# A change to a kernel

A Trainium2 kernel in raw Bass. Each change is traced through the code before it is run; then its result is given, and at the end why.

## The kernel

This version passes the check below. Parts that the changes do not touch are left out, as marked.

~~~python
from contextlib import ExitStack
import concourse.bass as bass
from concourse import mybir
ALU = mybir.AluOpType
ACT = mybir.ActivationFunctionType
# ... lines 6 to 11 stand in the diff
LN_EPS = 1e-5
Q_EPS = 1e-8
ROUND_POS = 2.0 ** 23
UNIT = 2.0 ** -24
# ... lines 16 to 28 stand in the diff
    eng.wait_ge(sem, count)
def build(nc, x, ctx_in, w1, b1, w2, b2, out):
    NB, S, D = x.shape
    F = w1.shape[0]
    NI = S // P
    KD = D // P
    NF = F // P
# ... lines 36 to 52 stand in the diff
    w1_rows = w1.rearrange("(c p) d -> p c d", p=P)
# ... lines 54 to 60 stand in the diff
            return es.enter_context(nc.sbuf_tensor(name, shape, dt))
        def sem(name):
            return es.enter_context(nc.semaphore(name))
        xq = sb("xq", [P, NB * KD * S], F16)
        arena = xq[:, :].bitcast(F32)
        o = NF * D + NF * D // 2
        rs = [arena[:, o + n * ROW:o + (n + 1) * ROW].rearrange("p (i d) -> p i d", i=NI) for n in range(2)]
# ... lines 68 to 72 left out
        w1T = sb("w1T", [P, KD, F], F16)
        w2T = sb("w2T", [P, NF, D], F16)
        ident = sb("ident", [P, P])
        ident_b = sb("ident_b", [P, P], F16)
        ones = sb("ones", [P, P])
        diag = sb("diag", [P, P])
# ... lines 79 to 92 left out
        qa = zrow
        qb = sb("qb", [P, NU])
        minus_round = sb("minus_round", [P, 1])
        wmax = [sb("wmax1", [P, NF]), sb("wmax2", [P, KD])]
        sw = [sb("sw1", [P, NF]), sb("sw2", [P, KD])]
        isw = [sb("isw1", [P, NF]), sb("isw2", [P, KD])]
        brow = sb("brow", [NF, P])
        brow2 = sb("brow2", [KD, P])
# ... lines 101 to 106 stand in the diff
        is2 = sb("is2", [P, 1])
        cmax = sb("cmax", [P, 6])
        cs1 = sb("cs1", [P, NF])
        bq1 = sb("bq1", [P, NF])
        hm = sb("hm", [P, 3, NF])
        hs = sb("hs", [P, NF])
        hb = sb("hb", [P, NF])
        cs2 = sb("cs2", [P, KD])
        bq2 = sb("bq2", [P, KD])
# ... lines 116 to 129 stand in the diff
        w_stage = [arena[:, 0:NF * D], work[:, 0:4 * ROW]]
        w_int_rows = arena[:, NF * D:NF * D + NF * D // 2].bitcast(F16)
        decays, impulse = xt[XS - 1][:, 0, :], xt[XS - 1][:, 1, :]
        ps = es.enter_context(nc.psum_tensor("ps", [P, 8, BANK], F32))
# ... lines 134 to 151 left out
        x2_stored = [sem(f"x2_stored{n}") for n in range(XS)]
# ... lines 153 to 156 left out
        w_int = sem("w_int")
        w_turned = sem("w_turned")
        w_kept = sem("w_kept")
        b_turned = sem("b_turned")
        b_kept = sem("b_kept")
# ... lines 162 to 168 stand in the diff
        hid_ready = sem("hid_ready")
# ... lines 170 to 188 stand in the diff
        def batches(eng, step, peeled=0):
            for j in range(STRAIGHT):
                step(j, j % XS, j // XS)
            with eng.Fori(AHEAD, NG - peeled) as g:
                for n in range(XS):
# ... lines 194 to 210 stand in the diff
            eng.dma_start(ct[n], ctx_rows[bass.ds(j, 1)].rearrange("b p i d -> (b p) i d")).then_inc(ctx_loaded[n], 16)
        def weight_halves(j):
            at = {1: (0, 0), 2: (0, 1), 5: (1, 0), 6: (1, 1)}.get(j) if isinstance(j, int) else None
# ... lines 214 to 230 stand in the diff
                if isinstance(j, int) and j == XS - 1:
                    sp.wait_ge(dve_step, 1)
                if not is_first(j, XS):
                    sp.wait_ge(x2_stored[n], g * 16)
                sp.dma_start(xt[n], x_rows[bass.ds(j, 1)].rearrange("b p i d -> (b p) i d")).then_inc(x_loaded[n], 16)
                for w, h in weight_halves(j):
                    rows = (NF, KD)[w]
# ... lines 238 to 240 left out
                if isinstance(j, int) and j == 2:
                    sp.dma_start(brow[:, :], b1_rows).then_inc(b_loaded, 16)
                    sp.dma_start(brow2[:, :], b2_rows).then_inc(b_loaded, 16)
                if not is_first(j, 2):
                    store_x2(j - 2, (n - 2) % XS)
            batches(sp, phase_a)
# ... lines 247 to 298 stand in the diff
            gp.memset(half[:, :], 0.5)
            gp.memset(per_row[:, :], 1.0 / D)
            gp.memset(eps[:, :], LN_EPS)
            gp.memset(ones[:, :], 1.0)
# ... lines 303 to 308 left out
            gp.memset(ident_b[:, :], 0.0).then_inc(gp_step, 1)
            gp.wait_ge(gp_step, 1)
            for m, w in ((impulse, S), (ident[:, :], P), (ident_b[:, :], P)):
                last = gp.affine_select(out=m, in_=m, compare_op=ALU.not_equal, fill=1.0, base=0,
                                        pattern=[[-1, w]], channel_multiplier=1)
            last.then_inc(consts_ready, 1)
            def row_stats(pw, st, mean, done, base):
# ... lines 316 to 320 left out
                gp.tensor_tensor(t[2], me, mo, ALU.subtract).then_inc(done, 1)
                gp.wait_ge(done, base + 1)
                gp.tensor_tensor(mean, t[0], half[:, 0:n], ALU.mult)
                gp.tensor_tensor(t[3], t[1], per_row[:, 0:n], ALU.mult)
                gp.tensor_tensor(t[4], t[2], half[:, 0:n], ALU.mult).then_inc(done, 1)
                gp.wait_ge(done, base + 2)
                gp.tensor_tensor(t[5], t[3], eps[:, 0:n], ALU.add)
                gp.tensor_tensor(t[6], t[4], t[4], ALU.mult).then_inc(done, 1)
                gp.wait_ge(done, base + 3)
                gp.tensor_tensor(t[7], t[5], t[6], ALU.add).then_inc(done, 1)
# ... lines 331 to 342 left out
            def round_weights(w, k):
# ... lines 344 to 346 left out
                for c in range(rows):
                    row = quarter.rearrange("p (c d) -> p c d", c=rows)[:, c, :]
                    last = gp.tensor_scalar(row, row, isw[w][:, k * rows + c:k * rows + c + 1], ROUND_ANY, ALU.mult, ALU.add)
                last.then_inc(w_rounded, 1)
# ... lines 351 to 365 left out
        def _(act):
            def tile_stats(j, n, g):
                for m, i in enumerate(range(NI - ACT_TILES, NI)):
                    at = j * (2 * ACT_TILES) + 2 * m
                    if m == 0:
                        act.wait_ge(x_loaded[n], (g + 1) * 16)
                    wait_count(act, act_step, at)
                    mean = st1[:, n, i, 1:2]
                    act.activation(unused, xt[n][:, i, :], ACT.Copy, scale=1.0 / D, accum_out=mean).then_inc(act_step, 1)
                    act.wait_ge(act_step, at + 1)
                    act.activation(st1[:, n, i, 4:5], mean, ACT.Copy)
                    last = act.activation(unused, xt[n][:, i, :], ACT.Square, bias=mean, scale=-1.0, accum_out=st1[:, n, i, 2:3])
                    last.then_inc(act_step, 1)
            def scale_scan(j, n):
                act.wait_ge(stats1_ready, j + 1)
                for i in range(NI):
                    act.wait_ge(scan_ready, j * NI + i + 1)
                    wait_count(act, x2_done, (j - 2) * NI + i + 1)
                    act.activation(rs[n % 2][:, i, :], ps[:, i, :], ACT.Copy, scale=rstd1[:, n, i:i + 1]).then_inc(scan_scaled, 1)
            def int_weights(w, k):
# ... lines 386 to 389 left out
                act.activation(w_int_rows[:, span], w_stage[w][:, span], ACT.Identity, bias=minus_round[:, 0:1]).then_inc(w_int, 1)
            def keep_weights(w, k):
                if (w, k) == (0, 0):
                    act.wait_ge(b_turned, 1)
                    act.activation(b1c[:, :], ps[:, 7, 0:NF], ACT.Copy)
                    act.activation(b2c[:, :], ps[:, 7, NF:NF + KD], ACT.Copy).then_inc(b_kept, 1)
                for h in range(2):
                    act.wait_ge(w_turned, 8 * w + 2 * k + h + 1)
                    bank = ps[:, 4 + (2 * k + h) % 4, :].bitcast(F16)
                    if w == 0:
                        act.activation(w1T[:, 2 * h:2 * h + 2, k * 4 * P:(k + 1) * 4 * P], bank.rearrange("p (a f) -> p a f", a=2),
                                       ACT.Copy).then_inc(w_kept, 1)
                    else:
                        act.activation(w2T[:, 8 * h:8 * h + 8, k * P:(k + 1) * P], bank.rearrange("p (a f) -> p a f", a=8),
                                       ACT.Copy).then_inc(w_kept, 1)
# ... lines 405 to 422 left out
                            keep_weights(w, k)
            batches(act, phase_a, peeled=1)
            scale_scan(NB - 1, XS - 1)
            for k in range(2, 4):
# ... lines 427 to 478 stand in the diff
            def link(ins):
                chained[0] += 1
                ins.then_inc(dve_step, 1)
                dve.wait_ge(dve_step, chained[0])
            dve.wait_ge(consts_ready, 1)
            link(dve.tensor_tensor_scan(decay_mat, decays, impulse, 0.0, ALU.mult, ALU.add))
            def weight_scales(w, h):
# ... lines 486 to 491 left out
                dve.reciprocal(isw[w][:, part], sw[w][:, part]).then_inc(w_scale, 1)
            def make_x2(j, n):
                dve.wait_ge(stats1_ready, j + 1)
                def product(i):
                    dve.wait_ge(scan_scaled, j * NI + i + 1)
                    dve.scalar_tensor_tensor(rs[n % 2][:, i, :], xt[n][:, i, :], mean1[:, n, i:i + 1], rs[n % 2][:, i, :],
                                             ALU.subtract, ALU.mult).then_inc(prod_done, 1)
# ... lines 499 to 501 left out
                def add(i):
# ... lines 503 to 521 left out
            def phase_a(j, n, g):
                dve.wait_ge(x_loaded[n], (g + 1) * 16)
                for i in range(NI - ACT_TILES):
                    last = dve.bn_stats(st1[:, n, i, :], xt[n][:, i, :])
                last.then_inc(stats1_in, 1)
                if not is_first(j):
                    make_x2(j - 1, (n - 1) % XS)
                for w, h in weight_halves(j):
                    weight_scales(w, h)
            batches(dve, phase_a)
            make_x2(NB - 1, XS - 1)
# ... lines 533 to 539 stand in the diff
                link(dve.reciprocal(t[0], cs))
                link(dve.tensor_tensor(t[1], b, t[0], ALU.mult))
                link(dve.tensor_scalar(t[2], t[1], -ROUND_POS, ROUND_POS, ALU.max, ALU.min))
                link(dve.tensor_scalar(t[3], t[2], 0.0, ROUND_POS, ALU.max, ALU.add))
                link(dve.tensor_scalar(t[4], t[3], ROUND_POS, None, ALU.subtract))
                link(dve.tensor_scalar(t[5], t[2], 0.0, ROUND_POS, ALU.min, ALU.subtract))
# ... lines 546 to 550 left out
            dve.wait_ge(stats2_ready, NB)
            link(dve.tensor_tensor(zrow[:, :], zrow[:, :], rstd2[:, :], ALU.mult))
            link(dve.tensor_reduce(cmax[:, 0:1], zrow[:, :], AX.X, ALU.max))
            over_partitions(cmax[:, 0:1], 1)
            link(dve.tensor_scalar(s1[:, :], cmax[:, 1:2], Q_EPS, 1.0 / 255.0, ALU.max, ALU.mult))
            link(dve.reciprocal(is1[:, :], s1[:, :]))
            link(dve.tensor_scalar(qa[:, :], rstd2[:, :], is1[:, 0:1], UNIT, ALU.mult, ALU.mult))
            dve.scalar_tensor_tensor(qb[:, :], mean2[:, :], -1.0, qa[:, :], ALU.mult, ALU.mult).then_inc(q_scales, 1)
            link(dve.tensor_scalar(cs1[:, :], sw[0][:, :], s1[:, 0:1], None, ALU.mult))
# ... lines 560 to 599 stand in the diff
            link(dve.tensor_reduce(cmax[:, 2:3], hm[:, 2, :], AX.X, ALU.max))
            link(dve.tensor_scalar(cmax[:, 3:4], cmax[:, 2:3], 0.0, None, ALU.max))
            over_partitions(cmax[:, 3:4], 2)
            link(dve.tensor_scalar(s2[:, :], cmax[:, 1:2], Q_EPS, 1.0 / 255.0, ALU.max, ALU.mult))
# ... lines 604 to 609 stand in the diff
                for k in range(KD):
                    dve.tensor_scalar(diag_cs[:, k * P:(k + 1) * P], ident[:, :], cs2[:, k:k + 1], PER_UNIT, ALU.mult, ALU.mult)
                    last = dve.tensor_scalar(diag_bq[:, k * P:(k + 1) * P], ident[:, :], bq2[:, k:k + 1], None, ALU.mult)
# ... lines 613 to 648 stand in the diff
                pe.wait_ge(w_int, 4 * w + k + 1)
                if (w, k) == (0, 0):
                    pe.wait_ge(b_loaded, 32)
                    pe.transpose(ps[:, 7, 0:NF], brow[:, :], ident[0:NF, 0:NF])
                    pe.transpose(ps[:, 7, NF:NF + KD], brow2[:, :], ident[0:KD, 0:KD]).then_inc(b_turned, 1)
                    pe.wait_ge(b_kept, 1)
                for h in range(2):
                    wait_count(pe, w_kept, 8 * w + 2 * k + h - 3)
                    bank = ps[:, 4 + (2 * k + h) % 4, :].bitcast(F16)
                    for n in range(8):
                        if w == 0:
                            at = k * 4 * D + (n % 4) * D + (2 * h + n // 4) * P
                        else:
                            at = k * F + (8 * h + n) * P
                        last = pe.transpose(bank[:, n * P:(n + 1) * P], w_int_rows[:, at:at + P], ident_b[:, :])
                    last.then_inc(w_turned, 1)
            def phase_a(j, n, g):
# ... lines 666 to 668 left out
                for i in range(NI):
                    wait_count(pe, scan_scaled, (j - 1) * NI + i + 1)
                    for k in range(i + 1):
                        last = pe.matmul(ps[:, i, :], decay_mat[:, (i - k) * P:(i - k + 1) * P], ct[n][:, k, :],
                                         start=(k == 0), stop=(k == i))
                    last.then_inc(scan_ready, 1)
                if isinstance(j, int):
                    for w, k in weight_quarters(j - 2):
                        if w == 0:
                            turn_weights(w, k)
            batches(pe, phase_a)
            for k in range(4):
# ... lines 681 to 782 stand in the diff
    import concourse.bacc as _bacc
    from concourse import mybir as _mybir
    from concourse.bass_utils import run_bass_kernel_spmd as _run
    nc = _bacc.Bacc("TRN2", target_bir_lowering=False, num_devices=1)
# ... lines 787 to 796 left out
~~~

## The check

Each version is built for the chip and then run in the instruction-level simulator with its race detector on. The run must end, and the outputs must be finite and agree with the reference within bounds. A version can fail by a data race, a semaphore race, a deadlock, NaN or inf, wrong values, a read of memory that it has not written, or a refusal by the build. The simulator fills memory that was never written with NaN and refuses most reads of bytes that still belong to an earlier tile.

## Change 1, to the kernel above

~~~diff
--- before.py
+++ after.py
@@ -6,6 +6,7 @@
 AX = mybir.AxisListType
 F32 = mybir.dt.float32
 F16 = mybir.dt.float16
+U16 = mybir.dt.uint16
 P = 128
 BANK = 512
 DECAY = 0.9
@@ -16,13 +17,18 @@
 PER_UNIT = 2.0 ** 24
 ROUND_ANY = 1.5 * 2.0 ** 23
 XS = 4
-HQ = 8
-HB = 4
-KEPT = 6
-NK = 3
 ACT_TILES = 2
-TURN_AT, KEEP_AT = 2, 3
 AHEAD = 2
+RECOMPUTED = (3, 9, 15, 21, 27)
+HELD = 2
+NXQ = 3
+NKEEP = 8
+NPAIR = 3
+NTURN = 3
+HQ = 12
+EDGE = 4
+EARLY = 4
+FRESH_AT = {2: (6, 9), 3: (5, 8, 11), 4: (5, 7, 9, 11)}
 def wait_count(eng, sem, count):
     if isinstance(count, int) and count <= 0:
         return
@@ -36,17 +42,32 @@
     NU = NB * NI
     ROW = NI * D
     NP2 = NF // 2
-    NC = NF - 2 * KEPT
-    def spread_over(n, k):
-        return [(q + 1) * k // n > q * k // n for q in range(n)]
-    kept_b = spread_over(NP2, KEPT)
-    searched = [q for q in range(NP2) if not kept_b[q]]
-    kept_at = [q for q in range(NP2) if kept_b[q]]
-    order_b = [(NC // 2 + sum(kept_b[:q])) if kept_b[q] else q - sum(kept_b[:q]) for q in range(NP2)]
-    kept_c = spread_over(NF, 2 * KEPT)
-    order_c = [(NC + sum(kept_c[:q])) if kept_c[q] else q - sum(kept_c[:q]) for q in range(NF)]
-    place_c = {f: q for q, f in enumerate(order_c)}
-    assert D == BANK and S == BANK and NI == KD == 4 and NF % HQ == 0 and NB % XS == 0
+    held = list(range(NB - HELD, NB))
+    stored = [b for b in range(NB) if b not in held and b not in RECOMPUTED]
+    passing = [b for b in range(NB) if b not in RECOMPUTED]
+    copied = stored + held
+    per_group = len(stored) // len(RECOMPUTED)
+    NLOAD = len(stored) * NP2
+    assert per_group * len(RECOMPUTED) == len(stored)
+    turns_c = list(held)
+    for g, r in enumerate(RECOMPUTED):
+        turns_c += stored[g * per_group:(g + 1) * per_group] + [r]
+    fresh_in = {}
+    for g in range(len(RECOMPUTED)):
+        left = NF - (EARLY if g == 0 else 0)
+        for m in range(per_group):
+            at = HELD + g * (per_group + 1) + m
+            many = left // (per_group - m)
+            fresh_in[at] = (g, NF - left, many)
+            left -= many
+    def xq_slot(b):
+        if b in RECOMPUTED:
+            return NXQ + RECOMPUTED.index(b)
+        return passing.index(b) % NXQ
+    def copy_index(b, q):
+        return copied.index(b) * NP2 + q
+    direct = [(b, q) for b in range(NB) for q in range(NP2) if b in RECOMPUTED or (b, q) == (NB - 1, NP2 - 1)]
+    assert D == BANK and S == BANK and NI == KD == 4 and NB % XS == 0
     x_rows = x.rearrange("b (i p) d -> b p i d", p=P)
     ctx_rows = ctx_in.rearrange("b (i p) d -> b p i d", p=P)
     out_rows = out.rearrange("b (i p) d -> b p i d", p=P)
@@ -54,7 +75,7 @@
     w2_rows = w2.rearrange("(k p) f -> p k f", p=P)
     b1_rows = b1.rearrange("(c p) -> c p", p=P)
     b2_rows = b2.rearrange("(k p) -> k p", p=P)
-    h_dram = nc.dram_tensor("hidden_scratch", [NB, KEPT, P, 2 * S], F32, kind="Internal").ap()
+    h_dram = nc.dram_tensor("hidden_scratch", [len(stored), NP2, P, 2 * S], F32, kind="Internal").ap()
     x2_dram = nc.dram_tensor("x2_scratch", [NB, P, ROW], F32, kind="Internal").ap()
     with ExitStack() as es:
         def sb(name, shape, dt=F32):
@@ -101,6 +122,7 @@
         b1c = sb("b1c", [P, NF])
         b2c = sb("b2c", [P, KD])
         rb = sb("rb", [P, 10, NF])
+        hs_int, hb_int = wmax[0], isw[0]
         s1 = sb("s1", [P, 1])
         is1 = sb("is1", [P, 1])
         s2 = sb("s2", [P, 1])
@@ -116,14 +138,25 @@
         cs2_bc = sb("cs2_bc", [P, D])
         bq2_bc = sb("bq2_bc", [P, D])
         work = sb("work", [P, 4 * ROW + 2 * D])
-        x2t = [work[:, n * ROW:(n + 1) * ROW].rearrange("p (i d) -> p i d", i=NI) for n in range(2)]
+        slots_at = [0, ROW, 2 * ROW + ROW // 2]
+        x2t = [work[:, at:at + ROW].rearrange("p (i d) -> p i d", i=NI) for at in slots_at]
+        x2c = x2t
         qi = work[:, 2 * ROW:2 * ROW + ROW // 2].bitcast(F16).rearrange("p (i d) -> p i d", i=NI)
-        hkeep = [work[:, 2 * ROW + (n + 1) * 2 * S:2 * ROW + (n + 2) * 2 * S].rearrange("p (n t) -> p n t", n=2) for n in range(NK)]
         hmax = work[:, 4 * ROW:4 * ROW + NB * NF]
-        x2c = work[:, 0:ROW].rearrange("p (i d) -> p i d", i=NI)
-        hload = [work[:, at:at + 2 * S].rearrange("p (n t) -> p n t", n=2) for at in (ROW, ROW + 2 * S, 4 * ROW)]
-        ot = work[:, 2 * ROW:3 * ROW].rearrange("p (i d) -> p i d", i=NI)
-        hq = work[:, 3 * ROW:3 * ROW + HQ * S // 2].bitcast(F16).rearrange("p (n t) -> p n t", n=HQ)
+        ot = work[:, 2 * ROW:2 * ROW + 2 * D].rearrange("p (i d) -> p i d", i=2)
+        PAIR = 2 * S
+        o = NF * D
+        hkeep = [arena[:, o + n * PAIR:o + (n + 1) * PAIR].rearrange("p (n t) -> p n t", n=2) for n in range(NKEEP)]
+        o += NKEEP * PAIR
+        hheld = [arena[:, o + n * PAIR:o + (n + 1) * PAIR].rearrange("p (n t) -> p n t", n=2) for n in range(HELD * NP2)]
+        late_at = o
+        hload = hkeep + hheld[2:]
+        NRING = len(hload)
+        hq = [xq[:, n * S:(n + 1) * S] for n in range(HQ)]
+        o = 3 * ROW + ROW // 2
+        fresh_hq = [work[:, o + n * (S // 2):o + (n + 1) * (S // 2)].bitcast(F16) for n in range(8)]
+        o = late_at
+        fresh_hq += [arena[:, o + n * (S // 2):o + (n + 1) * (S // 2)].bitcast(F16) for n in range(NF - 8)]
         decay_mat = work[:, 4 * ROW:4 * ROW + S]
         diag_cs, diag_bq = ot[:, 0, :], ot[:, 1, :]
         unused = work[:, 4 * ROW + S:4 * ROW + S + D]
@@ -162,7 +195,7 @@
         diag_ready = sem("diag_ready")
         spread_ready = sem("spread_ready")
         q_scales = sem("q_scales")
-        x2_loaded = [sem(f"x2_loaded{n}") for n in range(2)]
+        x2_loaded = [sem(f"x2_loaded{n}") for n in range(3)]
         x_scaled = sem("x_scaled")
         x_turned = sem("x_turned")
         xq_kept = sem("xq_kept")
@@ -170,19 +203,21 @@
         sums_maxed = sem("sums_maxed")
         kept_maxed = sem("kept_maxed")
         h_scales = sem("h_scales")
-        h_ready = sem("h_ready")
+        fresh_ready = sem("fresh_ready")
+        fresh_scaled = sem("fresh_scaled")
         h_scaled = sem("h_scaled")
         acc_ready = sem("acc_ready")
         acc_read = sem("acc_read")
         out_scales = sem("out_scales")
         hq_used = sem("hq_used")
         h_copied = sem("h_copied")
-        h_stored = [sem(f"h_stored{n}") for n in range(NK)]
-        h_loaded = [sem(f"h_loaded{n}") for n in range(NK)]
-        x2c_loaded = sem("x2c_loaded")
+        h_stored = [sem(f"h_stored{n}") for n in range(NKEEP)]
+        h_loaded = [sem(f"h_loaded{n}") for n in range(NRING)]
+        x2c_loaded = [sem(f"x2c_loaded{n}") for n in range(3)]
         bias_added = sem("bias_added")
         out_ready = sem("out_ready")
-        out_stored = sem("out_stored")
+        out_stored = [sem(f"out_stored{n}") for n in range(3)]
+        tail_stored = sem("tail_stored")
         NG = NB // XS
         STRAIGHT = AHEAD * XS
         block = es.enter_context(nc.Block())
@@ -194,17 +229,6 @@
                     step(g * XS + n, n, g)
             for j in range(NB - peeled * XS, NB):
                 step(j, j % XS, j // XS)
-        def pairs(eng, step, straight=1):
-            for t in range(2 * straight):
-                step(t, t % 2, t // 2)
-            with eng.Fori(straight, NB // 2) as g:
-                for n in range(2):
-                    step(g * 2 + n, n, g)
-        def singles(eng, step, straight=1):
-            for b in range(straight):
-                step(b)
-            with eng.Fori(straight, NB) as b:
-                step(b)
         def is_first(j, n=1):
             return isinstance(j, int) and j < n
         def load_ctx(eng, j, n):
@@ -214,17 +238,35 @@
             return [at] if at else []
         def weight_quarters(j):
             return [(w, 2 * h + n) for w, h in weight_halves(j - 1) for n in range(2)] if isinstance(j, int) else []
-        def tp_banks(n):
-            return ps[:, 4 + 2 * n:6 + 2 * n, :].rearrange("p n e -> p (n e)").bitcast(F16)
+        tp_banks = ps[:, 6:8, :].rearrange("p n e -> p (n e)").bitcast(F16)
+        def pair_banks(b, q):
+            bank = 2 * ((b * NP2 + q) % NPAIR)
+            return ps[:, bank:bank + 2, :]
+        def xq_rows(b, k):
+            at = xq_slot(b) * (KD * S) + k * S
+            return xq[:, at:at + S]
+        def direct_count(b, q):
+            return direct.index((b, q)) + 1
+        def fresh_bank(c):
+            return ps[:, 2 + c % 4, :]
+        def acc_bank(i):
+            return ps[:, (0, 1, 6, 7)[i], :]
+        ring_turns = [s for s, b in enumerate(turns_c) if b not in RECOMPUTED]
+        def ring_place(c):
+            return ring_turns[c // NF], c % NF
+        def ring_chunk(s, q):
+            return ring_turns.index(s) * NF + q
+        def all_stored_here(eng, done):
+            for n in range(XS):
+                eng.wait_ge(done[n], 16 * NG)
         @block.sync
         def _(sp):
             def store_x2(j, n):
                 sp.wait_ge(x2_done, (j + 1) * NI)
                 sp.dma_start(x2_dram[bass.ds(j, 1)].rearrange("b p m -> (b p) m"),
                              xt[n].rearrange("p i d -> p (i d)")).then_inc(x2_stored[n], 16)
-            def load_x2(t, n):
-                sp.dma_start(x2t[n].rearrange("p i d -> p (i d)"),
-                             x2_dram[bass.ds(t, 1)].rearrange("b p m -> (b p) m")).then_inc(x2_loaded[n], 16)
+            def load_x2(t):
+                sp.dma_start(x2t[t % 3].rearrange("p i d -> p (i d)"), x2_dram[t]).then_inc(x2_loaded[t % 3], 16)
             def phase_a(j, n, g):
                 if is_first(j):
                     load_ctx(sp, 0, 0)
@@ -247,52 +289,28 @@
             store_x2(NB - 2, XS - 2)
             store_x2(NB - 1, XS - 1)
             sp.wait_ge(w_int, 8)
-            for t in range(2):
-                load_x2(t, t)
-            for n in range(XS):
-                sp.wait_ge(x2_stored[n], 16 * NG)
-            def store_kept(b, k):
-                sp.wait_ge(h_copied, b * KEPT + k + 1)
-                sp.dma_start(h_dram[bass.ds(b, 1), k].rearrange("b p m -> (b p) m"),
-                             hkeep[k % NK].rearrange("p n t -> p (n t)")).then_inc(h_stored[k % NK], 16)
-            def phase_b(t, n, g):
-                if not is_first(t, 2):
-                    sp.wait_ge(x_scaled, t - 1)
-                    load_x2(t, n)
-                if not is_first(t, 3):
-                    for k in range(KEPT):
-                        store_kept(t - 3, k)
-            pairs(sp, phase_b, straight=2)
-            for b in range(NB - 3, NB):
-                for k in range(KEPT):
-                    store_kept(b, k)
-            for n in range(NK):
-                sp.wait_ge(h_stored[n], 16 * NB * KEPT // NK)
-            sp.wait_ge(h_scales, 1)
-            def load_kept(b, k):
-                if k >= NK:
-                    sp.wait_ge(h_scaled, b * NF + place_c[NC + 2 * (k - NK) + 1] + 1)
+            for t in range(3):
+                load_x2(t)
+            for n, b in enumerate(stored):
+                for q in range(NP2):
+                    c = copy_index(b, q)
+                    sp.wait_ge(h_copied, c + 1)
+                    sp.dma_start(h_dram[n, q], hkeep[c % NKEEP].rearrange("p n t -> p (n t)")).then_inc(h_stored[c % NKEEP], 16)
+            for n in range(NKEEP):
+                sp.wait_ge(h_stored[n], 16 * (NLOAD // NKEEP))
+            for c in range(NLOAD):
+                if c < NKEEP:
+                    sp.wait_ge(kept_maxed, NLOAD)
                 else:
-                    wait_count(sp, h_scaled, (b - 1) * NF + place_c[NC + 2 * (k - NK + KEPT) + 1] + 1)
-                sp.dma_start(hload[k % NK].rearrange("p n t -> p (n t)"),
-                             h_dram[bass.ds(b, 1), k].rearrange("b p m -> (b p) m")).then_inc(h_loaded[k % NK], 16)
-            def store_out(b):
-                sp.wait_ge(out_ready, (b + 1) * NI)
-                sp.dma_start(out_rows[bass.ds(b, 1)].rearrange("b p i d -> (b p) i d"), x2c).then_inc(out_stored, 16)
-            def phase_c(b):
-                for k in range(KEPT - 1):
-                    load_kept(b, k)
-                if not is_first(b):
-                    store_out(b - 1)
-                load_kept(b, KEPT - 1)
-                wait_count(sp, out_stored, b * 16)
-                sp.dma_start(x2c.rearrange("p i d -> p (i d)"),
-                             x2_dram[bass.ds(b, 1)].rearrange("b p m -> (b p) m")).then_inc(x2c_loaded, 16)
-            singles(sp, phase_c)
+                    sp.wait_ge(h_scaled, 2 * (c - NKEEP + 2 + 1))
+                sp.dma_start(hload[c % NRING].rearrange("p n t -> p (n t)"), h_dram[c // NP2, c % NP2]).then_inc(h_loaded[c % NRING], 16)
+            last = len(turns_c) - 1
             for i in range(NI):
-                sp.wait_ge(out_ready, (NB - 1) * NI + i + 1)
-                sp.dma_start(out_rows[NB - 1, :, i, :], x2c[:, i, :]).then_inc(out_stored, 16)
-            sp.wait_ge(out_stored, 16 * (NB - 1 + NI))
+                sp.wait_ge(out_ready, last * NI + i + 1)
+                sp.dma_start(out_rows[turns_c[last], :, i, :], x2c[last % 3][:, i, :]).then_inc(tail_stored, 16)
+            sp.wait_ge(tail_stored, 16 * NI)
+            for n in range(3):
+                sp.wait_ge(out_stored[n], 16 * len([m for m in range(last) if m % 3 == n]))
         @block.gpsimd
         def _(gp):
             gp.memset(minus_round[:, :], -ROUND_ANY)
@@ -427,52 +445,83 @@
                 int_weights(1, k)
             for k in range(4):
                 keep_weights(1, k)
-            def keep_sums(b, places):
-                for q in places:
-                    if kept_b[q]:
-                        k = order_b[q] - NC // 2
-                        act.wait_ge(hid_ready, b * NP2 + q + 1)
-                        if k >= NK or not is_first(b):
-                            act.wait_ge(kept_maxed, b * KEPT + k - NK + 1)
-                            act.wait_ge(h_stored[k % NK], b * (16 * KEPT // NK) + 16 * (k // NK))
-                        act.activation(hkeep[k % NK], ps[:, 2 * (q % 2):2 * (q % 2) + 2, :], ACT.Copy).then_inc(h_copied, 1)
-            def phase_b(t, n, g):
+            def keep_sums(b, q):
+                if b in RECOMPUTED:
+                    return
+                c = copy_index(b, q)
+                act.wait_ge(hid_ready, b * NP2 + q + 1)
+                if b in held:
+                    if c == NLOAD:
+                        all_stored_here(act, x2_stored)
+                    into = hheld[c - NLOAD]
+                else:
+                    if c >= NKEEP:
+                        act.wait_ge(kept_maxed, c - NKEEP + 1)
+                        act.wait_ge(h_stored[c % NKEEP], 16 * (c // NKEEP))
+                    into = hkeep[c % NKEEP]
+                act.activation(into, pair_banks(b, q), ACT.Copy).then_inc(h_copied, 1)
+            def quantize(t, i):
+                if i == 0:
+                    act.wait_ge(x2_loaded[t % 3], 16 * (t // 3 + 1))
+                    wait_count(act, x_turned, t)
+                act.activation(qi[:, i, :], x2t[t % 3][:, i, :], ACT.Relu, bias=qb[:, t * NI + i:t * NI + i + 1],
+                               scale=qa[:, t * NI + i:t * NI + i + 1]).then_inc(x_scaled, 1)
+            def load_x2(t):
+                act.wait_ge(x_scaled, (t - 2) * NI)
+                act.wait_ge(x2_stored[t % XS], 16 * (t // XS + 1))
+                act.dma_start(x2t[t % 3].rearrange("p i d -> p (i d)"), x2_dram[t]).then_inc(x2_loaded[t % 3], 16)
+            act.wait_ge(q_scales, 1)
+            for t in range(NB + 2):
                 for i in range(NI):
-                    if not is_first(t, 2):
-                        keep_sums(t - 2, range(i * NP2 // NI, (i + 1) * NP2 // NI))
-                    if i == 0:
-                        act.wait_ge(x2_loaded[n], (g + 1) * 16)
-                    if i == 0 and is_first(t):
-                        act.wait_ge(q_scales, 1)
-                    if i == 0:
-                        wait_count(act, x_turned, t)
-                    u = t * NI + i
-                    last = act.activation(qi[:, i, :], x2t[n][:, i, :], ACT.Relu, bias=qb[:, bass.ds(u, 1)], scale=qa[:, bass.ds(u, 1)])
-                last.then_inc(x_scaled, 1)
-            pairs(act, phase_b, straight=2)
-            keep_sums(NB - 2, range(NP2))
-            keep_sums(NB - 1, range(NP2))
+                    if t >= 2:
+                        keep_sums(t - 2, 2 * i)
+                        keep_sums(t - 2, 2 * i + 1)
+                    if t < NB:
+                        quantize(t, i)
+                    if i == 1 and 1 <= t and t + 2 < NB:
+                        load_x2(t + 2)
+            def load_x2c(s):
+                act.wait_ge(out_stored[s % 3], 16 * (s // 3))
+                act.dma_start(x2c[s % 3].rearrange("p i d -> p (i d)"), x2_dram[turns_c[s]]).then_inc(x2c_loaded[s % 3], 16)
+            def store_out(s):
+                act.wait_ge(out_ready, (s + 1) * NI)
+                act.dma_start(out_rows[turns_c[s]], x2c[s % 3]).then_inc(out_stored[s % 3], 16)
+            def passed(c):
+                if c < HQ:
+                    return -1
+                s, q = ring_place(c - HQ)
+                return s * NF + q
+            act.wait_ge(x_scaled, (NB - 2) * NI)
+            act.dma_start(x2c[2].rearrange("p i d -> p (i d)"), x2_dram[turns_c[2]]).then_inc(x2c_loaded[2], 16)
             act.wait_ge(h_scales, 1)
-            def phase_c(b):
-                for q, f in enumerate(order_c):
-                    if is_first(b) and q == 0:
-                        for n in range(NK):
-                            act.wait_ge(h_stored[n], 16 * NB * KEPT // NK)
-                    if q < HQ - 1:
-                        wait_count(act, hq_used, (b - 1) * (NF - 1) + q + HQ + 1)
-                    elif q == HQ - 1:
-                        wait_count(act, acc_ready, b * NI)
+            next_out, out_at, next_x2 = 0, 0, 3
+            for c in range(len(copied) * NF):
+                s, q = ring_place(c)
+                pair = c // 2
+                if c >= HQ:
+                    at, place = ring_place(c - HQ)
+                    if place == NF - 1:
+                        act.wait_ge(acc_ready, (at + 1) * NI)
                     else:
-                        act.wait_ge(hq_used, b * (NF - 1) + q - HQ + 1)
-                    if kept_c[q]:
-                        k, half_of = divmod(f - NC, 2)
-                        act.wait_ge(h_loaded[k % NK], b * (16 * KEPT // NK) + 16 * (k // NK + 1))
-                        src = hload[k % NK][:, half_of, :]
-                    else:
-                        act.wait_ge(h_ready, b * NC + f + 1)
-                        src = ps[:, f % HB, :]
-                    act.activation(hq[:, q % HQ, :], src, ACT.Relu, bias=hb[:, f:f + 1], scale=hs[:, f:f + 1]).then_inc(h_scaled, 1)
-            singles(act, phase_c)
+                        act.wait_ge(hq_used, (c - HQ) // NF * (NF - 1) + place + 1)
+                if pair < HELD * NP2:
+                    src = hheld[pair]
+                else:
+                    n = pair - HELD * NP2
+                    if c % 2 == 0:
+                        act.wait_ge(h_loaded[n % NRING], 16 * (n // NRING + 1))
+                    src = hload[n % NRING]
+                act.activation(hq[c % HQ], src[:, c % 2, :], ACT.Relu, bias=hb[:, q:q + 1], scale=hs[:, q:q + 1]).then_inc(h_scaled, 1)
+                if next_out < len(turns_c) - 1 and passed(c) >= NF * (next_out + 1) + 8:
+                    store_out(next_out)
+                    next_out, out_at = next_out + 1, passed(c)
+                if next_x2 < min(len(turns_c), next_out + 3) and passed(c) >= max(out_at + 7, NF * (next_x2 - 1) - 2):
+                    load_x2c(next_x2)
+                    next_x2 += 1
+            for m in range(next_out, len(turns_c) - 1):
+                store_out(m)
+            for m in range(next_x2, len(turns_c)):
+                load_x2c(m)
         @block.vector
         def _(dve):
             chained = [0]
@@ -533,7 +582,7 @@
             def over_partitions(col, spread):
                 dve.tensor_scalar(diag[:, :], ident[:, :], col, None, ALU.mult).then_inc(diag_ready, 1)
                 dve.wait_ge(spread_ready, spread)
-                link(dve.tensor_reduce(cmax[:, 1:2], ps[:, 4, 0:P], AX.X, ALU.max))
+                link(dve.tensor_reduce(cmax[:, 1:2], ps[:, 7, 0:P], AX.X, ALU.max))
             def round_bias(b, cs, bq):
                 w = b.shape[1]
                 t = [rb[:, k, 0:w] for k in range(10)]
@@ -560,40 +609,30 @@
             dve.wait_ge(b_kept, 1)
             round_bias(b1c[:, :], cs1[:, :], bq1[:, :])
             def max_sums(b, q):
-                dve.wait_ge(hid_ready, b * NP2 + q + 1)
-                dve.tensor_reduce(hmax[:, bass.ds(b * NF + 2 * order_b[q], 2)], ps[:, 2 * (q % 2):2 * (q % 2) + 2, :],
-                                  AX.X, ALU.max).then_inc(sums_maxed, 1)
-            def max_kept(b, q):
-                k = kept_at.index(q)
-                dve.wait_ge(h_copied, b * KEPT + k + 1)
-                dve.tensor_reduce(hmax[:, bass.ds(b * NF + 2 * order_b[q], 2)], hkeep[k % NK], AX.X, ALU.max).then_inc(kept_maxed, 1)
-            def keep_xq(b, n):
-                if is_first(b):
-                    for m in range(XS):
-                        dve.wait_ge(x2_stored[m], 16 * NG)
+                if (b, q) in direct:
+                    dve.wait_ge(hid_ready, b * NP2 + q + 1)
+                    src, done = pair_banks(b, q), sums_maxed
+                else:
+                    c = copy_index(b, q)
+                    dve.wait_ge(h_copied, c + 1)
+                    src, done = hheld[c - NLOAD] if b in held else hkeep[c % NKEEP], kept_maxed
+                dve.tensor_reduce(hmax[:, b * NF + 2 * q:b * NF + 2 * q + 2], src, AX.X, ALU.max).then_inc(done, 1)
+            def keep_xq(b):
                 dve.wait_ge(x_turned, b + 1)
-                dve.tensor_copy(xq[:, bass.ds(b * (KD * S), KD * S)], tp_banks(n)).then_inc(xq_kept, 1)
-            def max_pairs(b, places):
-                for q in places:
-                    if not kept_b[q]:
-                        max_sums(b, q)
-                    if q >= 1 and kept_b[q - 1]:
-                        max_kept(b, q - 1)
-                    elif q == 0 and not is_first(b):
-                        max_kept(b - 1, NP2 - 1)
-            def phase_b(t, n, g):
-                if not is_first(t, 2):
-                    max_pairs(t - 2, range(KEEP_AT))
-                if not is_first(t):
-                    keep_xq(t - 1, 1 - n)
-                if not is_first(t, 2):
-                    max_pairs(t - 2, range(KEEP_AT, NP2))
-            pairs(dve, phase_b, straight=2)
-            phase_b(NB, 0, NB // 2)
-            max_pairs(NB - 1, range(NP2))
-            max_kept(NB - 1, NP2 - 1)
-            dve.wait_ge(sums_maxed, NB * (NP2 - KEPT))
-            dve.wait_ge(kept_maxed, NB * KEPT)
+                if b == 0:
+                    dve.wait_ge(w_int, 8)
+                if b >= 1:
+                    dve.wait_ge(hid_ready, (b - 1) * NP2)
+                at = xq_slot(b) * (KD * S)
+                dve.tensor_copy(xq[:, at:at + KD * S], tp_banks).then_inc(xq_kept, 1)
+            keep_xq(0)
+            for b in range(NB):
+                for q in range(NP2):
+                    if q == 2 and b + 1 < NB:
+                        keep_xq(b + 1)
+                    max_sums(b, q)
+            dve.wait_ge(sums_maxed, len(direct))
+            dve.wait_ge(kept_maxed, len(copied) * NP2 - 1)
             link(dve.tensor_reduce(hm[:, 0, :], hmax.rearrange("p (b f) -> p f b", f=NF), AX.X, ALU.max))
             link(dve.scalar_tensor_tensor(hm[:, 1, :], hm[:, 0, :], PER_UNIT, cs1[:, :], ALU.mult, ALU.mult))
             link(dve.tensor_tensor(hm[:, 2, :], hm[:, 1, :], bq1[:, :], ALU.add))
@@ -604,6 +643,8 @@
             link(dve.reciprocal(is2[:, :], s2[:, :]))
             dve.tensor_scalar(hs[:, :], cs1[:, :], is2[:, 0:1], None, ALU.mult)
             dve.tensor_scalar(hb[:, :], bq1[:, :], is2[:, 0:1], UNIT, ALU.mult, ALU.mult).then_inc(h_scales, 1)
+            link(dve.tensor_scalar(hs_int[:, :], cs1[:, :], is2[:, 0:1], PER_UNIT, ALU.mult, ALU.mult))
+            link(dve.tensor_scalar(hb_int[:, :], bq1[:, :], is2[:, 0:1], None, ALU.mult))
             def output_scales():
                 link(dve.tensor_scalar(cs2[:, :], sw[1][:, :], s2[:, 0:1], None, ALU.mult))
                 round_bias(b2c[:, :], cs2[:, :], bq2[:, :])
@@ -613,36 +654,53 @@
                 last.then_inc(diag_ready, 1)
             def keep_output_scales():
                 dve.wait_ge(spread_ready, 3)
-                dve.tensor_copy(cs2_bc[:, :], ps[:, 5, :])
-                dve.tensor_copy(bq2_bc[:, :], ps[:, 6, :]).then_inc(out_scales, 1)
-            def scale_out(b, tiles=range(NI)):
-                for i in tiles:
-                    dve.wait_ge(acc_ready, b * NI + i + 1)
-                    wait_count(dve, out_ready, (b - 1) * NI + i + 1)
-                    dve.tensor_tensor(ot[:, i, :], ps[:, 4 + i, :], cs2_bc[:, :], ALU.mult).then_inc(acc_read, 1)
-            def add_bias(b, i):
-                if is_first(b) and i == 0:
+                dve.tensor_copy(cs2_bc[:, :], ps[:, 2, :])
+                dve.tensor_copy(bq2_bc[:, :], ps[:, 3, :]).then_inc(out_scales, 1)
+            def scale_out(s, i):
+                dve.wait_ge(acc_ready, s * NI + i + 1)
+                wait_count(dve, out_ready, s * NI + i - 1)
+                dve.tensor_tensor(ot[:, i % 2, :], acc_bank(i), cs2_bc[:, :], ALU.mult).then_inc(acc_read, 1)
+            def add_bias(s, i):
+                if s == 0 and i == 0:
                     dve.wait_ge(out_scales, 1)
-                dve.wait_ge(x2c_loaded, (b + 1) * 16)
-                dve.tensor_tensor(x2c[:, i, :], x2c[:, i, :], bq2_bc[:, :], ALU.add).then_inc(bias_added, 1)
-            def add_out(b, i):
-                dve.wait_ge(bias_added, b * NI + i + 1)
-                dve.wait_ge(acc_read, b * NI + i + 1)
-                dve.tensor_tensor(x2c[:, i, :], x2c[:, i, :], ot[:, i, :], ALU.add).then_inc(out_ready, 1)
-            def phase_c(b):
-                if is_first(b):
-                    output_scales()
+                if i == 0 and s < 2:
+                    dve.wait_ge(x2_loaded[s], 16 * ((NB - HELD + s) // 3 + 1))
+                elif i == 0:
+                    dve.wait_ge(x2c_loaded[s % 3], 16 * (s // 3 + (1 if s % 3 == 2 else 0)))
+                dve.tensor_tensor(x2c[s % 3][:, i, :], x2c[s % 3][:, i, :], bq2_bc[:, :], ALU.add).then_inc(bias_added, 1)
+            def add_out(s, i):
+                dve.wait_ge(bias_added, s * NI + i + 1)
+                dve.wait_ge(acc_read, s * NI + i + 1)
+                dve.tensor_tensor(x2c[s % 3][:, i, :], x2c[s % 3][:, i, :], ot[:, i % 2, :], ALU.add).then_inc(out_ready, 1)
+            def round_fresh(g, f):
+                if f >= 8 and g == 0:
+                    dve.wait_ge(h_scaled, 4)
+                elif g > 0:
+                    dve.wait_ge(acc_ready, NI * (HELD + g * (per_group + 1)))
+                dve.wait_ge(fresh_ready, g * NF + f + 1)
+                dve.tensor_scalar(fresh_hq[f].bitcast(U16), fresh_bank(g * NF + f), hs_int[:, f:f + 1], hb_int[:, f:f + 1],
+                                  ALU.mult, ALU.add).then_inc(fresh_scaled, 1)
+            for f in range(EARLY):
+                round_fresh(0, f)
+            output_scales()
+            for s in range(len(turns_c)):
+                if s == 0:
                     keep_output_scales()
                 else:
-                    scale_out(b - 1)
-                    for i in range(NI):
-                        add_out(b - 1, i)
+                    scale_out(s - 1, 0)
+                    for i in range(1, NI):
+                        scale_out(s - 1, i)
+                        add_out(s - 1, i - 1)
+                    add_out(s - 1, NI - 1)
+                g, f, many = fresh_in.get(s, (0, 0, 0))
                 for i in range(NI):
-                    add_bias(b, i)
-            singles(dve, phase_c, straight=2)
+                    if i < many:
+                        round_fresh(g, f + i)
+                    add_bias(s, i)
+            last = len(turns_c) - 1
             for i in range(NI):
-                scale_out(NB - 1, (i,))
-                add_out(NB - 1, i)
+                scale_out(last, i)
+                add_out(last, i)
         @block.tensor
         def _(pe):
             def turn_weights(w, k):
@@ -681,102 +739,86 @@
                 turn_weights(1, k)
             def spread(turn):
                 pe.wait_ge(diag_ready, turn)
-                pe.matmul(ps[:, 4, 0:P], ones[:, :], diag[:, :], start=True, stop=True).then_inc(spread_ready, 1)
+                pe.matmul(ps[:, 7, 0:P], ones[:, :], diag[:, :], start=True, stop=True).then_inc(spread_ready, 1)
             pe.wait_ge(w_kept, 16)
             spread(1)
             def first_product(bank, b, f):
                 for k in range(KD):
-                    last = pe.matmul(ps[:, bank, :], w1T[:, k, f * P:(f + 1) * P], xq[:, bass.ds(b * (KD * S) + k * S, S)],
-                                     start=(k == 0), stop=(k == KD - 1))
+                    last = pe.matmul(bank, w1T[:, k, f * P:(f + 1) * P], xq_rows(b, k), start=(k == 0), stop=(k == KD - 1))
                 return last
+            def pair_free(b, q):
+                if (b, q) in direct:
+                    pe.wait_ge(sums_maxed, direct_count(b, q))
+                else:
+                    pe.wait_ge(h_copied, copy_index(b, q) + 1)
             def hidden(b, q):
                 if q == 0:
                     pe.wait_ge(xq_kept, b + 1)
-                if q >= 2:
-                    before, bb = q - 2, b
-                else:
-                    before, bb = q - 2 + NP2, b - 1
-                if not is_first(bb, 0):
-                    if kept_b[before]:
-                        pe.wait_ge(h_copied, bb * KEPT + order_b[before] - NC // 2 + 1)
-                    else:
-                        pe.wait_ge(sums_maxed, bb * (NP2 - KEPT) + searched.index(before) + 1)
-                first_product(2 * (q % 2), b, 2 * order_b[q])
-                first_product(2 * (q % 2) + 1, b, 2 * order_b[q] + 1).then_inc(hid_ready, 1)
-            def turn_x(b, n):
-                pe.wait_ge(x_scaled, b + 1)
-                wait_count(pe, xq_kept, b - 1)
+                turn = b * NP2 + q - NPAIR
+                if turn >= 0:
+                    pair_free(turn // NP2, turn % NP2)
+                banks = pair_banks(b, q)
+                first_product(banks[:, 0, :], b, 2 * q)
+                first_product(banks[:, 1, :], b, 2 * q + 1).then_inc(hid_ready, 1)
+            def turn_x(b):
+                pe.wait_ge(x_scaled, (b + 1) * NI)
+                wait_count(pe, xq_kept, b)
                 for k in range(KD):
                     for i in range(NI):
-                        last = pe.transpose(tp_banks(n)[:, k * S + i * P:k * S + (i + 1) * P], qi[:, i, k * P:(k + 1) * P], ident_b[:, :])
+                        last = pe.transpose(tp_banks[:, k * S + i * P:k * S + (i + 1) * P], qi[:, i, k * P:(k + 1) * P], ident_b[:, :])
                 last.then_inc(x_turned, 1)
-            def phase_b(t, n, g):
-                if not is_first(t, 2):
-                    for q in range(TURN_AT):
-                        hidden(t - 2, q)
-                if not is_first(t):
-                    turn_x(t - 1, 1 - n)
-                if not is_first(t, 2):
-                    for q in range(TURN_AT, NP2):
-                        hidden(t - 2, q)
-            pairs(pe, phase_b, straight=2)
-            phase_b(NB, 0, NB // 2)
-            for q in range(NP2):
-                hidden(NB - 1, q)
+            turn_x(0)
+            for b in range(NB):
+                for q in range(NP2):
+                    if q == 2 and b + 1 < NB:
+                        turn_x(b + 1)
+                    hidden(b, q)
+            def fresh_chunk(g, f):
+                c = g * NF + f
+                if c < 4:
+                    turn = NB * NP2 - 3 + c // 2
+                    pair_free(turn // NP2, turn % NP2)
+                elif c < 6:
+                    pe.wait_ge(out_scales, 1)
+                wait_count(pe, fresh_scaled, c - 3)
+                first_product(fresh_bank(c), RECOMPUTED[g], f).then_inc(fresh_ready, 1)
+            def second_product(s, i, q):
+                first, final = q == 0, q == NF - 1
+                fresh = turns_c[s] in RECOMPUTED
+                if i == 0:
+                    if fresh:
+                        pe.wait_ge(fresh_scaled, RECOMPUTED.index(turns_c[s]) * NF + q + 1)
+                    else:
+                        pe.wait_ge(h_scaled, ring_chunk(s, q) + 1)
+                if first:
+                    wait_count(pe, acc_read, (s - 1) * NI + i + 1)
+                src = fresh_hq[q] if fresh else hq[ring_chunk(s, q) % HQ]
+                last = pe.matmul(acc_bank(i), src[:, i * P:(i + 1) * P], w2T[:, q, :], start=first, stop=final)
+                if final:
+                    last.then_inc(acc_ready, 1)
+                elif i == NI - 1 and not fresh:
+                    last.then_inc(hq_used, 1)
+            for f in range(EARLY):
+                fresh_chunk(0, f)
             spread(2)
-            def hidden_chunk(b, f):
-                if f >= HB:
-                    pe.wait_ge(h_scaled, b * NF + place_c[f - HB] + 1)
-                else:
-                    wait_count(pe, h_scaled, (b - 1) * NF + place_c[f - HB + NC] + 1)
-                first_product(f % HB, b, f).then_inc(h_ready, 1)
-            def second_product(b, q):
-                pe.wait_ge(h_scaled, b * NF + q + 1)
+            for s in range(len(turns_c)):
                 for i in range(NI):
-                    if q == 0:
-                        wait_count(pe, acc_read, (b - 1) * NI + i + 1)
-                    last = pe.matmul(ps[:, 4 + i, :], hq[:, q % HQ, i * P:(i + 1) * P], w2T[:, order_c[q], :],
-                                     start=(q == 0), stop=(q == NF - 1))
-                    if q == NF - 1:
-                        last.then_inc(acc_ready, 1)
-                if q < NF - 1:
-                    last.then_inc(hq_used, 1)
-            LAG = 4
-            GAP = 2
-            def phase_c(b):
-                per = -(-NF // NC)
-                late = list(range(NF - LAG, NF))
-                own = list(range(NF - LAG))
-                if is_first(b):
-                    for f in range(NC):
-                        hidden_chunk(b, f)
-                        if f == NC - 3:
-                            pe.wait_ge(diag_ready, 3)
-                            pe.matmul(ps[:, 5, :], ones[:, :], diag_cs, start=True, stop=True)
-                            pe.matmul(ps[:, 6, :], ones[:, :], diag_bq, start=True, stop=True).then_inc(spread_ready, 1)
-                    pe.wait_ge(out_scales, 1)
-                    for q in own:
-                        second_product(b, q)
-                    return
-                for f in range(NC):
-                    hidden_chunk(b, f)
-                    if late:
-                        for q in late[:per]:
-                            second_product(b - 1, q)
-                        late = late[per:]
-                        left = GAP
-                    elif left > 1:
-                        left -= 1
-                    else:
-                        for q in own[:per]:
-                            second_product(b, q)
-                        own = own[per:]
-                for q in own:
-                    second_product(b, q)
-            pe.wait_ge(sums_maxed, NB * len(searched))
-            singles(pe, phase_c)
-            for q in range(NF - LAG, NF):
-                second_product(NB - 1, q)
+                    for q in range(EDGE):
+                        second_product(s, i, q)
+                g, f, many = fresh_in.get(s, (0, 0, 0))
+                for q in range(EDGE, NF - EDGE):
+                    for i in range(NI):
+                        second_product(s, i, q)
+                    if many and q in FRESH_AT[many]:
+                        fresh_chunk(g, f + FRESH_AT[many].index(q))
+                    if s == 0 and q == NF - EDGE - 1:
+                        pe.wait_ge(diag_ready, 3)
+                        pe.wait_ge(fresh_scaled, 2)
+                        pe.matmul(ps[:, 2, :], ones[:, :], diag_cs, start=True, stop=True)
+                        pe.matmul(ps[:, 3, :], ones[:, :], diag_bq, start=True, stop=True).then_inc(spread_ready, 1)
+                for i in range(NI):
+                    for q in range(NF - EDGE, NF):
+                        second_product(s, i, q)
 _INS = ["x", "ctx_1024", "L0_ffn_w1", "L0_ffn_b1", "L0_ffn_w2", "L0_ffn_b2"]
 def kernel(**inputs):
     import numpy as _np
~~~

### Trace

1. Hunks in order.
- New dtype `U16` and constants `RECOMPUTED`, `HELD=2`, `NXQ=3`, `NKEEP=8`, `NPAIR=3`, `HQ=12`, `EDGE`, `EARLY`, `FRESH_AT`.
- Lists `held`, `stored`, `copied`, `turns_c`, `fresh_in`, `direct`; `h_dram` resized.
- `hs_int`, `hb_int` alias `wmax[0]`, `isw[0]`.
- New layout: three `x2t`/`x2c` slots, two-row `ot`, `hkeep`, `hheld`, `hload`, `hq`, `fresh_hq`.
- New semaphores, per slot for loads and stores.
- PSUM: `tp_banks` 6-7, `pair_banks` 0-5, `fresh_bank` 2-5, `acc_bank` 0, 1, 6, 7, spread on bank 7.
- Phases B and C rewritten on sp, act, dve and pe.

2. Sizes. `D=S=512`, `ROW=2048`. The shapes are not printed; NB=32 and NF=16 fit the assert and the arena. That gives 25 stored batches, `per_group=5`, `NP2=8`, `NLOAD=200`, `NRING=22`. `many` is 2,2,2,3,3 for g=0 and 3,3,3,3,4 later, all keys of `FRESH_AT`.

3. Layout in fp32 words.
- Arena (32768): eight xq slots 0-8192, `hkeep` 8192-16384, `hheld` 16384-32768. It fits exactly.
- `work` (9216): x2 slots at 0, 2048, 5120; `qi` and `ot` 4096-5120; `fresh_hq[0..7]` 7168-9216.
- Is an alias overwritten early? `keep_xq(0)` waits `w_int` 8 for `w_stage[0]`. The first `hheld` write follows `all_stored_here`. `fresh_hq[4..5]` cover `hmax`, whose reduce is linked before. `fresh_hq[8..15]` cover `hheld[0..1]` and wait `h_scaled` 4.
- `hq` covers slots 0-2 and is written after `h_scales`, which follows `hid_ready` 256.
- The placement of `xt` and `ct` is left out.

4. x2 loads. sp loads t=0..2 with the `x2_stored` waits removed. Phase A's `sp.wait_ge(x2_stored[n], g * 16)` already passed those stores at j=4..6. Act's `load_x2(3)` waits `x_scaled` 4, the end of batch 0 in slot 0; `load_x2(31)` waits 116, the end of batch 28. Batches 30 and 31 stay in slots 0 and 1, and `add_bias` waits 176 on each, eleven loads. `x2c[2]` reloads after `x_scaled` 120, batch 29. These counts agree.

5. Phase B progress. `quantize(t,0)` waits `x_turned` t; `turn_x(t-1)` comes after `hidden(t-2,1)` and needs only act's previous trip and `xq_kept` t-1. `keep_xq(b)` overwrites the slot of a batch at least three back and waits `hid_ready` (b-1)*8. `keep_sums` at c=8 waits `kept_maxed` 1 and `h_stored[0]` 16. The final `kept_maxed` is 27*8-1=215, as waited. No cycle forms.

6. Pair (31,7). Can two engines touch one bank together? `direct` includes `(b, q) == (NB - 1, NP2 - 1)`, but `keep_sums` returns early only `if b in RECOMPUTED`.
- Turn 255 % 3 = 0, so the pair is in banks 0 and 1.
- Act: `act.wait_ge(hid_ready, b * NP2 + q + 1)` = 256, then `act.activation(into, pair_banks(b, q), ACT.Copy)`.
- DVE: `dve.wait_ge(hid_ready, b * NP2 + q + 1)` = 256, then `tensor_reduce` with `src = pair_banks(b, q)`.
- DVE's last `h_copied` wait is 215, for pair (31,6); this copy raises 216. Act waits on no `sums_maxed`.
One increment releases both reads, over all 128 partitions. The Trainium skill, "PSUM — Partial Sum Buffer", states that two engines on the same bank and quadrant at once collide, a ScalarE read against a VectorE read included, and that colliding readers get wrong data. Every other pair has a single PSUM reader, since DVE otherwise reads `hkeep` or `hheld`. This is an unordered bank conflict, at the end of phase B.

7. Later bank reuse. `fresh_chunk` c=0,1 (banks 2,3) frees turn 253, with 253%3=1; c=2,3 (banks 4,5) frees turn 254. The third spread waits `fresh_scaled` 2; c=4,5 wait `out_scales`; later chunks wait c-3. Accumulators at s=0 wait `h_scaled` 1, behind `h_scales` and the linked read of bank 7. `turn_x(0)` follows `q_scales` through `x_scaled`. All are ordered.

8. Reload ring. c<8 waits `kept_maxed` 200 and `h_stored` 400. c=8 fills `hheld[2]`, read by chunks 4 and 5, and waits 6. c=21 fills `hheld[15]` and waits 32. c=22 refills slot 0, read by chunks 32 and 33, and waits 34. The last load, c=199, waits 388 of 432.

9. `hq` ring. `hq_used` rises at i=3 for q=0..14 in ascending order, fifteen per ring turn; q=15 is covered by `acc_ready` (at+1)*4. PE's tail q=12..15 needs slots freed by q=0..3, done earlier in that turn. `round_fresh` for g=1 waits `acc_ready` 32, the end of recomputed turn 7. Each accumulation group has its own bank, so one `start` clears no other group.

10. Outputs. `scale_out(s,2)` waits `out_ready` 4s+1, raised by `add_out(s,0)` issued just before. `load_x2c(3)` waits `out_stored[0]` 16; s=5 expects `x2c_loaded[2]` 32. Across turn 7, `passed` jumps from 111 to 128: store 6 at 128, load 9 at 135, well before PE's turn 10 depends on it. The last `passed` is 483; store 28 comes at 472 and load 31 at 479, so the tail loop only stores 29 and 30. Nothing blocks.

11. `round_fresh`. DVE reads PSUM, takes two fp32 pointer scalars written by linked instructions, and writes SBUF as `U16`, which is legal placement. The units match `hs` and `hb` scaled by `PER_UNIT`. There is no `max` with 0, so the Relu depends on negatives clamping in the conversion to uint16. The Trainium skill does not say how that conversion treats negatives or rounds. Wrapping would give fp16 NaN patterns, truncation wrong values. This stays open and lies after step 6.

12. Weighing. The semaphore counts, rings and aliases close. The first fault met is step 6: ScalarE and VectorE read banks 0 and 1 after the same `hid_ready` increment, and no schedule orders them. The uint16 conversion is a possible later fault. A pass needs the detector to allow two readers on one bank and the conversion to clamp. The forecast is a PSUM bank conflict reported as a data race.

Verdict before the run: it fails with a data race (chance of passing: 36 in 100).

### Result

The version failed with a data race.

~~~text
PsumBankConflict: PSUM bank conflict (core 0): Activation READ(ps) and the earlier DVE READ(ps) both use PSUM bank 0, partitions 0-31, and nothing orders them: the earlier instruction is DVE instruction #897 and engine Activation is only synchronized with DVE instructions through #883.
Prior Instruction I-5536 : DVE TensorReduce wait:S[hid_ready]>=256 out=[dt.float32@work_set+8702:[[9216, 128], [1, 2]]] in=[dt.float32@ps_set:[[4096, 128], [512, 2], [1, 512]]] op=AluOpType.max axis=AxisListType.X  update:S[sums_maxed]++1
Current Instruction I-3272 : ACT Activation wait:S[hid_ready]>=256 out=[dt.float32@xq_set+31744:[[32768, 128], [1, 1024]]] in=[dt.float32@ps_set:[[4096, 128], [1, 1024]], 0, 1, 0] func=ActivationFunctionType.Copy  update:S[h_copied]++1
~~~

## Trying a fix

Step 6 found this fault: the message's I-5536 is DVE's `max_sums` and I-3272 is Activation's `keep_sums` for pair (31,7), both released by `hid_ready` 256, with bank 0 in both reads. A repair must order the copy after the reduce. `sums_maxed`, raised by that reduce, supplies this without dropping the direct read.

~~~diff
--- before.py
+++ after.py
@@ -454,4 +454,6 @@
                     if c == NLOAD:
                         all_stored_here(act, x2_stored)
+                    if (b, q) in direct:
+                        act.wait_ge(sums_maxed, direct_count(b, q))
                     into = hheld[c - NLOAD]
                 else:
~~~

Pair (31,7) is entry 41 of `direct`, so the copy waits for all 41 increments of `sums_maxed`, the last being the conflicting reduce. That reduce needs `hid_ready` 256, and DVE's earlier wait needs only copy 215, so no cycle forms. PE and DVE wait for no copy 216. The main remaining risk is a hidden fault in phase C, above all the uint16 conversion of negatives and its rounding in `round_fresh`. Chance of passing: 72 in 100.

The patched version passed the check.

The run confirms that the wait on `sums_maxed` removes the conflict and that nothing later fails the check; the patched version was not run on a chip. The patch cures the fault. It gives up the overlap of the last copy with the last reduce and keeps the direct read. That a repair must order the copy after the reduce was too strict: the opposite order, a wait of DVE on `h_copied` 216 before that read, would also part the two.

## Why change 1 failed

The rule comes from the message and from the Trainium skill, "PSUM — Partial Sum Buffer", which agree: two engines must not use one bank and quadrant at once, even if both only read. In the earlier passing kernel, `if kept_b[q]` in `keep_sums` and `if not kept_b[q]` before `max_sums(b, q)` gave each pair one PSUM reader.

A chip would be harmed: by the same page, overlapping reads raise `PSUM_COLLISION` and mostly return wrong data (not run).

The trace in hindsight. Step 6 decided it, and its finding holds. Its reason for the other pairs is incomplete: in the recomputed batches DVE reads PSUM directly too, and there the single reader comes from the early return in `keep_sums`.

Step 2 guessed NB=32 and NF=16; the wait of 256 and the row pitch 32768 confirm them. Step 3 left the placement of `xt` and `ct` open because those lines are left out.

Step 11's possible second fault, the `U16` write in `round_fresh` with no clamp at 0, stands unchanged in the patched version. It does no harm in the simulator with the check's inputs; how the chip converts negatives was not run.

To carry over. When a change lets one engine read a PSUM result directly as a special case, check whether another engine can still access that bank and quadrant with nothing ordering the two. Accesses by two engines to one bank and quadrant, reads included, need an order through semaphores. Otherwise one engine can read the SBUF copy, after waiting for that copy.
